# A change to a kernel

A Trainium2 kernel in Tile for eight cores. Each change is traced through the code before it is run; then its result is given, and at the end why.

## The inputs

From the reference program:

~~~python
kernel_name = 'mk_metaformer_d1_conv_nchw2048_r4_c02cf1'
_drawn_inputs = setup_float32
def setup_float32(seed: int=0):
    np.random.seed(seed)
    _w = jnp.asarray
    def _rec_inputs():
        import jax
        import jax.numpy as jnp
        _gk = jax.random.key(0)
        x = -0.0002221 + 1 * jax.random.normal(jax.random.fold_in(_gk, 1), (16, 512, 24, 8), jnp.float32)
        return x
    x = _rec_inputs()
    def _L0_conv_setup():
        import jax, jax.numpy as jnp
        from jax import lax
        import numpy as np
        B, C, H, W = (16, 512, 24, 8)
        CR = C // 8
        key = jax.random.key(0)
        k1, k2, k3, k4 = jax.random.split(key, 4)
        x = jax.random.normal(k1, (B, C, H, W), dtype=jnp.float32)
        fc1_w = jax.random.normal(k2, (CR, C), dtype=jnp.float32) * (1.0 / np.sqrt(C))
        fc2_w = jax.random.normal(k3, (C, CR), dtype=jnp.float32) * (1.0 / np.sqrt(CR))
        sa_w = jax.random.normal(k4, (1, 2, 7, 7), dtype=jnp.float32) * 0.1
        return {'x': x, 'fc1_w': fc1_w, 'fc2_w': fc2_w, 'sa_w': sa_w}
    _L0_conv_all = _L0_conv_setup()
    _L0_conv_in = {k: v for k, v in _L0_conv_all.items() if k in ('fc1_w', 'fc2_w', 'sa_w')}
    del _L0_conv_all
    def _L0_ffn_setup():
        import jax, jax.numpy as jnp
        import numpy as np
        EPS = 1e-05
        def _bitlinear(x, w):
            rms = jax.lax.rsqrt(jnp.maximum(jnp.mean(w * w), EPS))
            w_quant = jnp.clip(jnp.round(w * rms), -1.0, 1.0) / rms
            w_quant = jax.lax.stop_gradient(w_quant - w) + w
            scale = 127.0 / jnp.maximum(jnp.max(jnp.abs(x), axis=-1, keepdims=True), EPS)
            x_quant = jnp.clip(jnp.round(x * scale), -128.0, 127.0) / scale
            x_quant = jax.lax.stop_gradient(x_quant - x) + x
            return jnp.einsum('bsd,fd->bsf', x_quant, w_quant)
        key = jax.random.key(0)
        k1, k2, k3 = jax.random.split(key, 3)
        n_embd, d_ff = (512, 2048)
        B, S = (4, 512)
        x = jax.random.normal(k1, (B, S, n_embd), dtype=jnp.float32)
        w1 = jax.random.normal(k2, (d_ff, n_embd), dtype=jnp.float32) * 0.02
        w2 = jax.random.normal(k3, (n_embd, d_ff), dtype=jnp.float32) * 0.02
        return {'x': x, 'w1': w1, 'w2': w2}
    _L0_ffn_all = _L0_ffn_setup()
    _L0_ffn_in = {k: v for k, v in _L0_ffn_all.items() if k in ('w1', 'w2')}
    del _L0_ffn_all
    return {'x': x, 'L0_conv_fc1_w': _L0_conv_in['fc1_w'], 'L0_conv_fc2_w': _L0_conv_in['fc2_w'], 'L0_conv_sa_w': _L0_conv_in['sa_w'], 'L0_ffn_w1': _L0_ffn_in['w1'], 'L0_ffn_w2': _L0_ffn_in['w2']}
def setup_float32(seed=0):
    import zlib
    import numpy as np
    out = dict(_drawn_inputs(seed))
    spreads = {}
    factors = {}
    for name, (base, spread) in spreads.items():
        noise = np.random.default_rng([zlib.crc32(name.encode()), seed]).standard_normal(out[name].shape)
        drawn = base * np.exp(spread * noise) if base else spread * noise
        out[name] = jnp.asarray(drawn.astype(out[name].dtype))
    for name, factor in factors.items():
        out[name] = (out[name] * factor).astype(out[name].dtype)
    return out
def setup_inputs():
    return {k: jnp.asarray(v).astype(jnp.bfloat16) for k, v in setup_float32(0).items()}
~~~

## The kernel

This version passes the check below.

~~~python
import concourse.bass as bass
from concourse import mybir
from concourse.masks import make_identity
F32 = mybir.dt.float32
BF = mybir.dt.bfloat16
FP16 = mybir.dt.float16
ALU = mybir.AluOpType
ACT = mybir.ActivationFunctionType
AX = mybir.AxisListType
MAGIC = 1536.0
MESH = ("core_a", "core_b", "hbm")
PIECES = {0: [(0, 0, 128), (1, 0, 64)], 1: [(1, 64, 128), (2, 0, 128)]}
def input_shard_spec():
    return {
        "x": (MESH, None, None, None),
        "L0_ffn_w1": (MESH, None),
        "L0_ffn_w2": (None, MESH),
    }
def kernel(tc, ins, outs):
    nc = tc.nc
    x, fc1, fc2, saw = ins["x"], ins["L0_conv_fc1_w"], ins["L0_conv_fc2_w"], ins["L0_conv_sa_w"]
    w1, w2 = ins["L0_ffn_w1"], ins["L0_ffn_w2"]
    out = outs[0]
    V, S, T, G, SY = nc.vector, nc.scalar, nc.tensor, nc.gpsimd, nc.sync
    with (
        tc.sbuf_pool(name="const", bufs=1) as cp,
        tc.tile_pool(name="dram", bufs=1, space=bass.MemoryType.DRAM) as dp,
        tc.psum_pool(name="ps", bufs=1) as pp,
    ):
        def psA(shape, dt, name):
            return pp.tile(shape, dt, tag="A", bufs=4, name=name)
        def psT(shape, dt, name):
            return pp.tile(shape, dt, tag="T", bufs=2, name=name)
        def psB(shape, dt, name):
            return pp.tile(shape, dt, tag="B", bufs=1, name=name)
        def psM(shape, dt, name):
            return pp.tile(shape, dt, tag="M", bufs=1, name=name)
        def sb(shape, dt, name, bufs=None, tag=None):
            return cp.tile(shape, dt, name=name, tag=tag or name, bufs=bufs or 1)
        sumall = sb([1, 8, 2], F32, "sumall")
        w1all = sb([128, 8, 4, 256], BF, "w1all")
        w2all = sb([128, 8, 2, 512], BF, "w2all")
        gath = [sb([128, 8, 4, 192], BF, f"gath{b}") for b in range(2)]
        xs = sb([128, 4, 384], BF, "xs")
        xv = x.rearrange("b (p j) h w -> p b j (h w)", j=4)
        w1r = sb([128, 2, 512], BF, "w1r")
        w2r = sb([128, 4, 256], BF, "w2r")
        fc1r = sb([64, 512], BF, "fc1r")
        fc2r = sb([128, 4, 64], BF, "fc2r")
        sar = sb([1, 98], BF, "sar")
        SY.dma_start(out=xs[:, :, 0:192], in_=xv[:, 0])
        S.dma_start(out=w1r[:], in_=w1.rearrange("(i p) c -> p i c", i=2))
        SY.dma_start(out=xs[:, :, 192:384], in_=xv[:, 1])
        S.dma_start(out=w2r[:], in_=w2.rearrange("(p j) f -> p j f", j=4))
        SY.dma_start(out=sar[:], in_=saw.rearrange("a c h w -> a (c h w)"))
        SY.dma_start(out=fc1r[:], in_=fc1[:, :])
        SY.dma_start(out=fc2r[:], in_=fc2.rearrange("(p j) r -> p j r", j=4))
        idf = sb([128, 128], F32, "idf")
        make_identity(nc, idf[:])
        idb = sb([128, 128], BF, "idb")
        V.tensor_copy(idb[:], idf[:])
        idh = sb([128, 128], FP16, "idh")
        V.tensor_copy(idh[:], idf[:])
        rev = sb([96, 96], BF, "rev")
        G.memset(rev[:], 0.0)
        G.affine_select(out=rev[:], in_=rev[:], compare_op=ALU.not_equal, fill=1.0,
                        base=-95, pattern=[[1, 96]], channel_multiplier=1)
        ones = sb([128, 128], F32, "ones")
        V.memset(ones[:], 1.0)
        sel = sb([128, 3, 2], BF, "sel")
        V.memset(sel[:], 0.0)
        V.memset(sel[:, 0, 0:1], 1.0)
        V.memset(sel[0:64, 1, 0:1], 1.0)
        V.memset(sel[64:128, 1, 1:2], 1.0)
        V.memset(sel[:, 2, 1:2], 1.0)
        nhalf = sb([128, 1], F32, "nhalf")
        V.memset(nhalf[:], -0.5)
        phalf = sb([128, 2], F32, "phalf")
        V.memset(phalf[:], 0.5)
        NP = 47 * 15
        pad = sb([1, 2, 47, 15], BF, "pad")
        V.memset(pad[:], 0.0)
        sav = sar[:].rearrange("o (c h w) -> o c h w", c=2, h=7)
        for ch, scl in ((0, 1.0 / 1024.0), (1, 0.5)):
            V.tensor_scalar(out=pad[:, ch, 20:27, 4:11], in0=sav[:, ch], scalar1=scl, scalar2=None, op0=ALU.mult)
        pd = dp.tile([1, 2 * NP], BF, name="pd")
        SY.dma_start(out=pd[:], in_=pad[:].rearrange("o c a b -> o (c a b)"))
        thalf = []
        for hf in range(2):
            t = sb([96, 2, 360], BF, f"thalf{hf}")
            for ch in range(2):
                src = pd[0:1, 0:1].copy()
                src = bass.AP(tensor=src.tensor, offset=src.offset + ch * NP + hf * 12 * 15,
                              ap=[[15, 12], [1, 8], [1, 353]])
                SY.dma_start(out=t[:, ch, 0:353], in_=src)
            tcmp = sb([96, 2, 24, 8], BF, f"tcmp{hf}")
            G.tensor_copy(tcmp[:], t[:].rearrange("p c (h w) -> p c h w", w=15)[:, :, :, 0:8])
            thalf.append(tcmp[:].rearrange("p c h w -> p c (h w)"))
        tz = {}
        for name, b, prow, t0, nt, c0 in (("A", 0, 0, 0, 128, 0), ("B", 0, 0, 128, 64, 0),
                                          ("C", 1, 64, 0, 64, 64), ("D", 1, 0, 64, 128, 64)):
            tt = sb([128, 2, 256], BF, f"tz{name}")
            G.memset(tt[:], 0.0)
            pt = psT([128, 2, 192], BF, "tzp")
            for ch in range(2):
                for hf in range(2):
                    T.matmul(
                        pt[prow:prow + nt, ch, 96 * (1 - hf):96 * (1 - hf) + 96],
                        lhsT=thalf[hf][:, ch, t0:t0 + nt],
                        rhs=rev[:], is_transpose=True)
            V.tensor_copy(tt[prow:prow + nt, :, c0:c0 + 192], pt[prow:prow + nt, :, :])
            tz[name] = tt
        pt = psT([128, 4, 64], BF, "fc1p")
        for j in range(4):
            T.transpose(pt[:, j, :], fc1r[:, j:512:4], idb[0:64, 0:64])
        fc1T = sb([128, 4, 64], BF, "fc1T")
        S.copy(fc1T[:], pt[:])
        pt = psT([64, 4, 128], BF, "fc2p")
        for j in range(4):
            T.transpose(pt[:, j, :], fc2r[:, j, :], idb[:])
        fc2T = sb([64, 512], BF, "fc2T")
        S.copy(fc2T[:], pt[:].rearrange("p j c -> p (j c)"))
        cc_cm = tc.collective(
            replica_groups=[list(range(8))],
            shared_outs=[sumall[:], w1all[:], w2all[:], gath[0][:], gath[1][:]], sems=5)
        cc = cc_cm.__enter__()
        ssum = sb([128, 2], F32, "ssum")
        sq = sb([128, 1024], BF, "sq", bufs=2)
        S.activation(sq[:], w1r[:].rearrange("p i c -> p (i c)"), ACT.Square, accum_out=ssum[:, 0:1])
        sq = sb([128, 1024], BF, "sq", bufs=2)
        S.activation(sq[:], w2r[:].rearrange("p i c -> p (i c)"), ACT.Square, accum_out=ssum[:, 1:2])
        pm = psM([1, 2], F32, "pm_sum")
        T.matmul(pm[:], lhsT=ones[:, 0:1], rhs=ssum[:], start=True, stop=True)
        mysum = sb([1, 2], F32, "mysum")
        V.tensor_copy(mysum[:], pm[:])
        inc = cc.remote_dma_broadcast_einops(sumall[:], mysum[:], remote_sem=cc.sems[0], repeat="R p f -> S p R f")
        cc.wait_inc(cc.sems[0], inc, acquire=[sumall[:]])
        w1t = sb([128, 4, 256], BF, "w1t")
        pt = psT([128, 4, 256], BF, "w1p")
        for j in range(4):
            for i in range(2):
                T.transpose(pt[:, j, i * 128:(i + 1) * 128], w1r[:, i, j:512:4], idb[:])
        S.copy(w1t[:], pt[:])
        w2t = sb([128, 2, 512], BF, "w2t")
        pt = psT([128, 2, 512], BF, "w2p")
        for j in range(4):
            for i in range(2):
                T.transpose(pt[:, i, j * 128:(j + 1) * 128], w2r[:, j, i * 128:(i + 1) * 128], idb[:])
        S.copy(w2t[:], pt[:])
        pm = psM([128, 16], F32, "pm_bc")
        T.matmul(pm[:], lhsT=ones[0:1, :], rhs=sumall[:].rearrange("o r k -> o (r k)"), start=True, stop=True)
        gg = sb([128, 2], F32, "gg")
        V.tensor_reduce(gg[:], pm[:].rearrange("p (r k) -> p k r", k=2), axis=AX.X, op=ALU.add)
        V.tensor_scalar(out=gg[:], in0=gg[:], scalar1=1.0 / (2048 * 512), scalar2=1e-5, op0=ALU.mult, op1=ALU.max)
        gs = sb([128, 2], F32, "gs")
        G.tensor_tensor(out=gs[:], in0=gg[:], in1=phalf[:], op=ALU.pow)
        th = sb([128, 2, 2], F32, "th")
        V.tensor_scalar(out=th[:, 0, :], in0=gs[:], scalar1=0.5, scalar2=None, op0=ALU.mult)
        V.tensor_scalar(out=th[:, 1, :], in0=gs[:], scalar1=-0.5, scalar2=None, op0=ALU.mult)
        wq = []
        for k, (wt, allt, pat) in enumerate(((w1t, w1all, "R p j f -> S p R j f"), (w2t, w2all, "R p j f -> S p R j f"))):
            sh = list(wt.shape)
            pos = sb(sh, BF, f"wpos{k}")
            neg = sb(sh, BF, f"wneg{k}")
            q = sb(sh, BF, f"wq{k}")
            V.tensor_scalar(out=pos[:], in0=wt[:], scalar1=th[:, 0, k:k + 1], scalar2=None, op0=ALU.is_gt)
            V.tensor_scalar(out=neg[:], in0=wt[:], scalar1=th[:, 1, k:k + 1], scalar2=None, op0=ALU.is_lt)
            V.tensor_tensor(out=q[:], in0=pos[:], in1=neg[:], op=ALU.subtract)
            fl = allt[:].rearrange("p r a b -> p r (a b)")
            inc = cc.remote_dma_broadcast_einops(fl, q[:].rearrange("p a b -> p (a b)"),
                                                 remote_sem=cc.sems[1 + k], repeat="R p f -> S p R f")
            cc.wait_inc(cc.sems[1 + k], inc, acquire=[allt[:]])
        xt, xn = [], []
        pT = [pp.tile([128, 2, 384], BF, tag="A", bufs=4, name=f"xnT{h}") for h in range(2)]
        for c in range(3):
            px = psT([128, 512], BF, "xp")
            for j in range(4):
                T.transpose(px[:, j * 128:(j + 1) * 128], xs[:, j, c * 128:(c + 1) * 128], idb[:])
            xtc = sb([128, 512], BF, f"xt{c}")
            S.copy(xtc[:], px[:])
            st = sb([128, 6], F32, f"st{c}")
            V.bn_stats(st[:], px[:])
            mv = sb([128, 2], F32, f"mv{c}")
            V.bn_aggr(mv[:], st[:])
            V.tensor_scalar(out=mv[:, 1:2], in0=mv[:, 1:2], scalar1=1e-6, scalar2=None, op0=ALU.add)
            rs = sb([128, 1], F32, f"rs{c}")
            G.tensor_tensor(out=rs[:], in0=mv[:, 1:2], in1=nhalf[:], op=ALU.pow)
            xnc = sb([128, 512], BF, f"xn{c}")
            V.tensor_scalar(out=xnc[:], in0=xtc[:], scalar1=mv[:, 0:1], scalar2=rs[:], op0=ALU.subtract, op1=ALU.mult)
            for j in range(4):
                T.transpose(pT[j // 2][:, j % 2, c * 128:(c + 1) * 128], xnc[:, j * 128:(j + 1) * 128], idb[:])
            xt.append(xtc)
            xn.append(xnc)
        x1 = [sb([128, 512], BF, f"x1_{c}") for c in range(3)]
        y2 = [sb([128, 512], BF, f"y2_{c}") for c in range(3)]
        ssb = [sb([128, 2], BF, f"ssb{c}") for c in range(3)]
        for b in range(2):
            pool = sb([128, 4, 2], BF, f"pool{b}")
            pv = psM([128, 4], F32, "pm_avg")
            cs = [c for c, _, _ in PIECES[b]]
            for j in range(4):
                for n, c in enumerate(cs):
                    T.matmul(pv[:, j:j + 1], lhsT=xn[c][:, j * 128:(j + 1) * 128], rhs=sel[:, c, b:b + 1],
                             start=(n == 0), stop=(n == len(cs) - 1))
            S.mul(pool[:, :, 0], pv[:], 1.0 / 192.0)
            for h in range(2):
                V.tensor_reduce(pool[:, 2 * h:2 * h + 2, 1], pT[h][:, :, b * 192:(b + 1) * 192], axis=AX.X, op=ALU.max)
            ph = psM([64, 2], F32, "pm_h")
            for j in range(4):
                T.matmul(ph[:], lhsT=fc1T[:, j, :], rhs=pool[:, j, :], start=(j == 0), stop=(j == 3))
            hr = sb([64, 2], F32, f"hr{b}")
            V.tensor_scalar(out=hr[:], in0=ph[:], scalar1=0.0, scalar2=None, op0=ALU.max)
            hb = sb([64, 128], BF, f"hb{b}")
            V.tensor_scalar(out=hb[:], in0=ones[0:64, :], scalar1=hr[:, 0:1], scalar2=hr[:, 1:2], op0=ALU.mult, op1=ALU.add)
            pc = psA([128, 512], F32, "pca")
            T.matmul(pc[:], lhsT=hb[:], rhs=fc2T[:], start=True, stop=True)
            tca = sb([128, 512], BF, f"tca{b}")
            S.activation(tca[:], pc[:], ACT.Tanh, scale=0.5)
            acc = sb([128, 2], F32, f"acc{b}")
            for n, (c, p0, p1) in enumerate(PIECES[b]):
                V.scalar_tensor_tensor(out=y2[c][p0:p1, :], in0=tca[p0:p1, :], scalar=1.0, in1=xn[c][p0:p1, :],
                                       op0=ALU.add, op1=ALU.mult, accum_out=acc[p0:p1, n:n + 1])
                V.tensor_copy(ssb[c][p0:p1, 0:1], acc[p0:p1, n:n + 1])
                V.tensor_reduce(ssb[c][p0:p1, 1:2], y2[c][p0:p1, :], axis=AX.X, op=ALU.max)
            pg = psM([128, 2], F32, "pm_g")
            for n in range(2):
                k = 0
                for tn, (c, p0, p1) in zip("AB" if b == 0 else "CD", PIECES[b]):
                    for ch in range(2):
                        T.matmul(pg[:, n:n + 1], lhsT=tz[tn][p0:p1, ch, n * 128:(n + 1) * 128],
                                 rhs=ssb[c][p0:p1, ch:ch + 1], start=(k == 0), stop=(k == 3))
                        k += 1
            tg = sb([128, 2], F32, f"tg{b}")
            S.activation(tg[:], pg[:], ACT.Tanh, scale=0.5)
            V.tensor_scalar(out=tg[:], in0=tg[:], scalar1=0.25, scalar2=0.25, op0=ALU.mult, op1=ALU.add)
            for n, (c, p0, p1) in enumerate(PIECES[b]):
                V.scalar_tensor_tensor(out=x1[c][p0:p1, :], in0=y2[c][p0:p1, :], scalar=tg[p0:p1, n:n + 1],
                                       in1=xt[c][p0:p1, :], op0=ALU.mult, op1=ALU.add)
        w1v = w1all[:].rearrange("p r j f -> p j r f")
        oT = [sb([128, 4, 192], BF, f"oT{b}") for b in range(2)]
        for c in range(3):
            st = sb([128, 6], F32, f"st2{c}")
            V.bn_stats(st[:], x1[c][:])
            mv = sb([128, 2], F32, f"mv2{c}")
            V.bn_aggr(mv[:], st[:])
            V.tensor_scalar(out=mv[:, 1:2], in0=mv[:, 1:2], scalar1=1e-5, scalar2=None, op0=ALU.add)
            rs = sb([128, 1], F32, f"rs2{c}")
            G.tensor_tensor(out=rs[:], in0=mv[:, 1:2], in1=nhalf[:], op=ALU.pow)
            xc = sb([128, 512], BF, f"xc{c}")
            V.tensor_scalar(out=xc[:], in0=x1[c][:], scalar1=mv[:, 0:1], scalar2=None, op0=ALU.subtract)
            am = sb([128, 4], F32, f"am{c}")
            V.tensor_reduce(am[:, 0:1], xc[:], axis=AX.X, op=ALU.max, apply_absolute_value=True)
            V.tensor_scalar(out=am[:, 1:2], in0=am[:, 0:1], scalar1=rs[:], scalar2=1e-5, op0=ALU.mult, op1=ALU.max)
            V.reciprocal(am[:, 2:3], am[:, 1:2])
            V.tensor_scalar(out=am[:, 3:4], in0=am[:, 2:3], scalar1=rs[:], scalar2=127.0, op0=ALU.mult, op1=ALU.mult)
            q1 = sb([128, 512], FP16, f"q1{c}")
            V.tensor_scalar(out=q1[:], in0=xc[:], scalar1=am[:, 3:4], scalar2=MAGIC, op0=ALU.mult, op1=ALU.add)
            k1 = sb([128, 1], F32, f"k1{c}")
            V.tensor_scalar(out=k1[:], in0=am[:, 1:2], scalar1=gs[:, 0:1], scalar2=1.0 / 127.0, op0=ALU.mult, op1=ALU.mult)
            pq = psT([128, 4, 128], FP16, "q1p")
            for j in range(4):
                T.transpose(pq[:, j, :], q1[:, j * 128:(j + 1) * 128], idh[:])
            q1T = sb([128, 4, 128], BF, f"q1T{c}")
            V.tensor_scalar(out=q1T[:], in0=pq[:], scalar1=-MAGIC, scalar2=None, op0=ALU.add)
            h = sb([128, 2048], BF, f"h{c}")
            hm = sb([128, 8], F32, f"hm{c}")
            for n in range(4):
                pa = psA([128, 512], F32, "pa")
                for j in range(4):
                    T.matmul(pa[:], lhsT=q1T[:, j, :], rhs=w1v[:, j, 2 * n:2 * n + 2, :], start=(j == 0), stop=(j == 3))
                S.activation(h[:, n * 512:(n + 1) * 512], pa[:], ACT.Gelu, scale=k1[:])
                V.tensor_reduce(hm[:, n:n + 1], h[:, n * 512:(n + 1) * 512], axis=AX.X, op=ALU.max, apply_absolute_value=True)
            V.tensor_reduce(hm[:, 4:5], hm[:, 0:4], axis=AX.X, op=ALU.max)
            V.tensor_scalar(out=hm[:, 5:6], in0=hm[:, 4:5], scalar1=1e-5, scalar2=1.0 / 127.0, op0=ALU.max, op1=ALU.mult)
            V.reciprocal(hm[:, 6:7], hm[:, 5:6])
            V.tensor_scalar(out=hm[:, 7:8], in0=hm[:, 5:6], scalar1=gs[:, 1:2], scalar2=None, op0=ALU.mult)
            q2 = sb([128, 2048], FP16, f"q2{c}")
            V.tensor_scalar(out=q2[:], in0=h[:], scalar1=hm[:, 6:7], scalar2=MAGIC, op0=ALU.mult, op1=ALU.add)
            q2T = sb([128, 16, 128], BF, f"q2T{c}")
            for hf in range(2):
                pq = psT([128, 8, 128], FP16, "q2p")
                for k in range(8):
                    T.transpose(pq[:, k, :], q2[:, (hf * 8 + k) * 128:(hf * 8 + k + 1) * 128], idh[:])
                if hf == 0:
                    S.activation(q2T[:, 0:8, :], pq[:], ACT.Copy, bias=-MAGIC)
                else:
                    V.tensor_scalar(out=q2T[:, 8:16, :], in0=pq[:], scalar1=-MAGIC, scalar2=None, op0=ALU.add)
            po = psB([128, 512], F32, "po")
            for k in range(16):
                T.matmul(po[:], lhsT=q2T[:, k, :], rhs=w2all[:, k // 2, k % 2, :], start=(k == 0), stop=(k == 15))
            o = sb([128, 512], BF, f"o{c}")
            V.scalar_tensor_tensor(out=o[:], in0=po[:], scalar=hm[:, 7:8], in1=x1[c][:], op0=ALU.mult, op1=ALU.add)
            pq = psT([128, 4, 128], BF, "op")
            for j in range(4):
                T.transpose(pq[:, j, :], o[:, j * 128:(j + 1) * 128], idb[:])
            if c == 0:
                S.copy(oT[0][:, :, 0:128], pq[:])
            elif c == 1:
                S.copy(oT[0][:, :, 128:192], pq[:, :, 0:64])
                S.copy(oT[1][:, :, 0:64], pq[:, :, 64:128])
            else:
                S.copy(oT[1][:, :, 64:192], pq[:])
            if c >= 1:
                b = c - 1
                inc = cc.remote_dma_broadcast_einops(
                    gath[b][:].rearrange("p r j t -> p r (j t)"), oT[b][:].rearrange("p j t -> p (j t)"),
                    remote_sem=cc.sems[3 + b], repeat="R p f -> S p R f")
                cc.wait_inc(cc.sems[3 + b], inc, acquire=[gath[b][:]])
        cc_cm.__exit__(None, None, None)
        ov = out.rearrange("(r b) (p j) h w -> b p r (j h w)", b=2, j=4)
        for b in range(2):
            SY.dma_start(out=ov[b], in_=gath[b][:].rearrange("p r j t -> p r (j t)"))
~~~

## The check

Each version is built for the chip and then run in the instruction-level simulator with its race detector on. The run must end, and the outputs must be finite and agree with the reference within bounds. A version can fail by a data race, a semaphore race, a deadlock, NaN or inf, wrong values, a read of memory that it has not written, or a refusal by the build. The simulator fills memory that was never written with NaN and refuses most reads of bytes that still belong to an earlier tile. Tile gives a tile its slot at its first write; tiles of one tag take their slots in the order in which the code first writes them, while other ready work may be reordered; a deadlock over slots is found when the kernel is built. The race detector takes semaphore waits and drains, with what follows from them, as order. Queue order serves between TensorE's matmuls and transposes, except in the row-tile case below; on another engine it does not order a compute instruction's write after an earlier compute instruction's read, whatever the distance. It also counts as data races, when nothing orders them, two engines on one PSUM bank and 32-partition quadrant, reads included; two matmuls from different row tiles of one tiling mode into one bank and quadrant; and two Pool instructions in which different Q7 cores both read or both write the same 16 partitions, the cores being counted from each operand's start partition. A wait on an engine's compute instruction covers its earlier compute instructions. Most reads of SBUF or PSUM bytes last written under another tensor's name are refused, padding included.

## Change 1, to the kernel above

~~~diff
--- before.py
+++ after.py
@@ -1,5 +1,10 @@
 import concourse.bass as bass
 from concourse import mybir
+from concourse.libnrt import (
+    PhysicalAddress,
+    get_dma_mask_from_physical,
+    logical_to_physical_core_id,
+)
 from concourse.masks import make_identity
 F32 = mybir.dt.float32
 BF = mybir.dt.bfloat16
@@ -35,26 +40,38 @@
             return pp.tile(shape, dt, tag="B", bufs=1, name=name)
         def psM(shape, dt, name):
             return pp.tile(shape, dt, tag="M", bufs=1, name=name)
-        def sb(shape, dt, name, bufs=None, tag=None):
-            return cp.tile(shape, dt, name=name, tag=tag or name, bufs=bufs or 1)
+        def sb(shape, dt, name):
+            return cp.tile(shape, dt, name=name, tag=name, bufs=1)
         sumall = sb([1, 8, 2], F32, "sumall")
         w1all = sb([128, 8, 4, 256], BF, "w1all")
         w2all = sb([128, 8, 2, 512], BF, "w2all")
-        gath = [sb([128, 8, 4, 192], BF, f"gath{b}") for b in range(2)]
-        xs = sb([128, 4, 384], BF, "xs")
+        gath = [sb([128, 8, 768], BF, "gath0"), sb([128, 8, 384], BF, "gath1a"), sb([128, 8, 384], BF, "gath1b")]
+        xs = sb([128, 2, 4, 192], BF, "xs")
         xv = x.rearrange("b (p j) h w -> p b j (h w)", j=4)
         w1r = sb([128, 2, 512], BF, "w1r")
         w2r = sb([128, 4, 256], BF, "w2r")
         fc1r = sb([64, 512], BF, "fc1r")
         fc2r = sb([128, 4, 64], BF, "fc2r")
-        sar = sb([1, 98], BF, "sar")
-        SY.dma_start(out=xs[:, :, 0:192], in_=xv[:, 0])
+        pad = sb([94, 15], BF, "pad")
+        V.memset(pad[:], 0.0)
         S.dma_start(out=w1r[:], in_=w1.rearrange("(i p) c -> p i c", i=2))
-        SY.dma_start(out=xs[:, :, 192:384], in_=xv[:, 1])
-        S.dma_start(out=w2r[:], in_=w2.rearrange("(p j) f -> p j f", j=4))
-        SY.dma_start(out=sar[:], in_=saw.rearrange("a c h w -> a (c h w)"))
-        SY.dma_start(out=fc1r[:], in_=fc1[:, :])
+        SY.dma_start(out=w2r[:], in_=w2.rearrange("(p j) f -> p j f", j=4))
+        S.dma_start(out=xs[:, 0], in_=xv[:, 0])
+        SY.dma_start(out=xs[:, 1], in_=xv[:, 1])
+        for ch in range(2):
+            G.dma_start(out=pad[ch * 47 + 20:ch * 47 + 27, 4:11], in_=saw[0, ch])
+        S.dma_start(out=fc1r[:], in_=fc1[:, :])
         SY.dma_start(out=fc2r[:], in_=fc2.rearrange("(p j) r -> p j r", j=4))
+        cc_cm = tc.collective(
+            replica_groups=[list(range(8))],
+            shared_outs=[sumall[:], w1all[:], w2all[:], *[g[:] for g in gath]], sems=6)
+        cc = cc_cm.__enter__()
+        ones = sb([128, 128], F32, "ones")
+        V.memset(ones[:], 1.0)
+        nhalf = sb([128, 1], F32, "nhalf")
+        V.memset(nhalf[:], -0.5)
+        phalf = sb([128, 2], F32, "phalf")
+        V.memset(phalf[:], 0.5)
         idf = sb([128, 128], F32, "idf")
         make_identity(nc, idf[:])
         idb = sb([128, 128], BF, "idb")
@@ -65,76 +82,53 @@
         G.memset(rev[:], 0.0)
         G.affine_select(out=rev[:], in_=rev[:], compare_op=ALU.not_equal, fill=1.0,
                         base=-95, pattern=[[1, 96]], channel_multiplier=1)
-        ones = sb([128, 128], F32, "ones")
-        V.memset(ones[:], 1.0)
         sel = sb([128, 3, 2], BF, "sel")
         V.memset(sel[:], 0.0)
         V.memset(sel[:, 0, 0:1], 1.0)
         V.memset(sel[0:64, 1, 0:1], 1.0)
         V.memset(sel[64:128, 1, 1:2], 1.0)
         V.memset(sel[:, 2, 1:2], 1.0)
-        nhalf = sb([128, 1], F32, "nhalf")
-        V.memset(nhalf[:], -0.5)
-        phalf = sb([128, 2], F32, "phalf")
-        V.memset(phalf[:], 0.5)
-        NP = 47 * 15
-        pad = sb([1, 2, 47, 15], BF, "pad")
-        V.memset(pad[:], 0.0)
-        sav = sar[:].rearrange("o (c h w) -> o c h w", c=2, h=7)
-        for ch, scl in ((0, 1.0 / 1024.0), (1, 0.5)):
-            V.tensor_scalar(out=pad[:, ch, 20:27, 4:11], in0=sav[:, ch], scalar1=scl, scalar2=None, op0=ALU.mult)
-        pd = dp.tile([1, 2 * NP], BF, name="pd")
-        SY.dma_start(out=pd[:], in_=pad[:].rearrange("o c a b -> o (c a b)"))
-        thalf = []
-        for hf in range(2):
-            t = sb([96, 2, 360], BF, f"thalf{hf}")
-            for ch in range(2):
-                src = pd[0:1, 0:1].copy()
-                src = bass.AP(tensor=src.tensor, offset=src.offset + ch * NP + hf * 12 * 15,
-                              ap=[[15, 12], [1, 8], [1, 353]])
-                SY.dma_start(out=t[:, ch, 0:353], in_=src)
-            tcmp = sb([96, 2, 24, 8], BF, f"tcmp{hf}")
-            G.tensor_copy(tcmp[:], t[:].rearrange("p c (h w) -> p c h w", w=15)[:, :, :, 0:8])
-            thalf.append(tcmp[:].rearrange("p c h w -> p c (h w)"))
-        tz = {}
-        for name, b, prow, t0, nt, c0 in (("A", 0, 0, 0, 128, 0), ("B", 0, 0, 128, 64, 0),
-                                          ("C", 1, 64, 0, 64, 64), ("D", 1, 0, 64, 128, 64)):
-            tt = sb([128, 2, 256], BF, f"tz{name}")
-            G.memset(tt[:], 0.0)
-            pt = psT([128, 2, 192], BF, "tzp")
-            for ch in range(2):
-                for hf in range(2):
-                    T.matmul(
-                        pt[prow:prow + nt, ch, 96 * (1 - hf):96 * (1 - hf) + 96],
-                        lhsT=thalf[hf][:, ch, t0:t0 + nt],
-                        rhs=rev[:], is_transpose=True)
-            V.tensor_copy(tt[prow:prow + nt, :, c0:c0 + 192], pt[prow:prow + nt, :, :])
-            tz[name] = tt
-        pt = psT([128, 4, 64], BF, "fc1p")
-        for j in range(4):
-            T.transpose(pt[:, j, :], fc1r[:, j:512:4], idb[0:64, 0:64])
-        fc1T = sb([128, 4, 64], BF, "fc1T")
-        S.copy(fc1T[:], pt[:])
-        pt = psT([64, 4, 128], BF, "fc2p")
-        for j in range(4):
-            T.transpose(pt[:, j, :], fc2r[:, j, :], idb[:])
-        fc2T = sb([64, 512], BF, "fc2T")
-        S.copy(fc2T[:], pt[:].rearrange("p j c -> p (j c)"))
-        cc_cm = tc.collective(
-            replica_groups=[list(range(8))],
-            shared_outs=[sumall[:], w1all[:], w2all[:], gath[0][:], gath[1][:]], sems=5)
-        cc = cc_cm.__enter__()
         ssum = sb([128, 2], F32, "ssum")
-        sq = sb([128, 1024], BF, "sq", bufs=2)
+        sq = sb([128, 1024], BF, "sq")
         S.activation(sq[:], w1r[:].rearrange("p i c -> p (i c)"), ACT.Square, accum_out=ssum[:, 0:1])
-        sq = sb([128, 1024], BF, "sq", bufs=2)
-        S.activation(sq[:], w2r[:].rearrange("p i c -> p (i c)"), ACT.Square, accum_out=ssum[:, 1:2])
+        sq2 = sb([128, 1024], BF, "sq2")
+        w2f = w2r[:].rearrange("p i c -> p (i c)")
+        V.scalar_tensor_tensor(out=sq2[:], in0=w2f, scalar=1.0, in1=w2f, op0=ALU.mult, op1=ALU.mult,
+                               accum_out=ssum[:, 1:2])
         pm = psM([1, 2], F32, "pm_sum")
         T.matmul(pm[:], lhsT=ones[:, 0:1], rhs=ssum[:], start=True, stop=True)
         mysum = sb([1, 2], F32, "mysum")
         V.tensor_copy(mysum[:], pm[:])
         inc = cc.remote_dma_broadcast_einops(sumall[:], mysum[:], remote_sem=cc.sems[0], repeat="R p f -> S p R f")
         cc.wait_inc(cc.sems[0], inc, acquire=[sumall[:]])
+        def tok_views(c):
+            if c == 0:
+                return [(slice(0, 128), xs[:, 0, :, 0:128])]
+            if c == 2:
+                return [(slice(0, 128), xs[:, 1, :, 64:192])]
+            return [(slice(0, 64), xs[:, 0, :, 128:192]), (slice(64, 128), xs[:, 1, :, 0:64])]
+        xt, xn = [], []
+        pT = [pp.tile([128, 2, 384], BF, tag="A", bufs=4, name=f"xnT{h}") for h in range(2)]
+        for c in range(3):
+            px = psT([128, 512], BF, "xp")
+            for j in range(4):
+                for psl, v in tok_views(c):
+                    T.transpose(px[psl, j * 128:(j + 1) * 128], v[:, j, :], idb[:])
+            st = sb([128, 6], F32, f"st{c}")
+            V.bn_stats(st[:], px[:])
+            xtc = sb([128, 512], BF, f"xt{c}")
+            S.copy(xtc[:], px[:])
+            mv = sb([128, 2], F32, f"mv{c}")
+            V.bn_aggr(mv[:], st[:])
+            V.tensor_scalar(out=mv[:, 1:2], in0=mv[:, 1:2], scalar1=1e-6, scalar2=None, op0=ALU.add)
+            rs = sb([128, 1], F32, f"rs{c}")
+            G.tensor_tensor(out=rs[:], in0=mv[:, 1:2], in1=nhalf[:], op=ALU.pow)
+            xnc = sb([128, 512], BF, f"xn{c}")
+            V.tensor_scalar(out=xnc[:], in0=xtc[:], scalar1=mv[:, 0:1], scalar2=rs[:], op0=ALU.subtract, op1=ALU.mult)
+            for j in range(4):
+                T.transpose(pT[j // 2][:, j % 2, c * 128:(c + 1) * 128], xnc[:, j * 128:(j + 1) * 128], idb[:])
+            xt.append(xtc)
+            xn.append(xnc)
         w1t = sb([128, 4, 256], BF, "w1t")
         pt = psT([128, 4, 256], BF, "w1p")
         for j in range(4):
@@ -157,8 +151,7 @@
         th = sb([128, 2, 2], F32, "th")
         V.tensor_scalar(out=th[:, 0, :], in0=gs[:], scalar1=0.5, scalar2=None, op0=ALU.mult)
         V.tensor_scalar(out=th[:, 1, :], in0=gs[:], scalar1=-0.5, scalar2=None, op0=ALU.mult)
-        wq = []
-        for k, (wt, allt, pat) in enumerate(((w1t, w1all, "R p j f -> S p R j f"), (w2t, w2all, "R p j f -> S p R j f"))):
+        def ternary(k, wt, allt):
             sh = list(wt.shape)
             pos = sb(sh, BF, f"wpos{k}")
             neg = sb(sh, BF, f"wneg{k}")
@@ -170,31 +163,50 @@
             inc = cc.remote_dma_broadcast_einops(fl, q[:].rearrange("p a b -> p (a b)"),
                                                  remote_sem=cc.sems[1 + k], repeat="R p f -> S p R f")
             cc.wait_inc(cc.sems[1 + k], inc, acquire=[allt[:]])
-        xt, xn = [], []
-        pT = [pp.tile([128, 2, 384], BF, tag="A", bufs=4, name=f"xnT{h}") for h in range(2)]
-        for c in range(3):
-            px = psT([128, 512], BF, "xp")
-            for j in range(4):
-                T.transpose(px[:, j * 128:(j + 1) * 128], xs[:, j, c * 128:(c + 1) * 128], idb[:])
-            xtc = sb([128, 512], BF, f"xt{c}")
-            S.copy(xtc[:], px[:])
-            st = sb([128, 6], F32, f"st{c}")
-            V.bn_stats(st[:], px[:])
-            mv = sb([128, 2], F32, f"mv{c}")
-            V.bn_aggr(mv[:], st[:])
-            V.tensor_scalar(out=mv[:, 1:2], in0=mv[:, 1:2], scalar1=1e-6, scalar2=None, op0=ALU.add)
-            rs = sb([128, 1], F32, f"rs{c}")
-            G.tensor_tensor(out=rs[:], in0=mv[:, 1:2], in1=nhalf[:], op=ALU.pow)
-            xnc = sb([128, 512], BF, f"xn{c}")
-            V.tensor_scalar(out=xnc[:], in0=xtc[:], scalar1=mv[:, 0:1], scalar2=rs[:], op0=ALU.subtract, op1=ALU.mult)
-            for j in range(4):
-                T.transpose(pT[j // 2][:, j % 2, c * 128:(c + 1) * 128], xnc[:, j * 128:(j + 1) * 128], idb[:])
-            xt.append(xtc)
-            xn.append(xnc)
+        ternary(0, w1t, w1all)
+        pt = psT([128, 4, 64], BF, "fc1p")
+        for j in range(4):
+            T.transpose(pt[:, j, :], fc1r[:, j:512:4], idb[0:64, 0:64])
+        fc1T = sb([128, 4, 64], BF, "fc1T")
+        S.copy(fc1T[:], pt[:])
+        pt = psT([64, 4, 128], BF, "fc2p")
+        for j in range(4):
+            T.transpose(pt[:, j, :], fc2r[:, j, :], idb[:])
+        fc2T = sb([64, 512], BF, "fc2T")
+        S.copy(fc2T[:], pt[:].rearrange("p j c -> p (j c)"))
+        NP = 47 * 15
+        pd = dp.tile([94, 15], BF, name="pd")
+        G.dma_start(out=pd[:], in_=pad[:])
+        thalf = []
+        for hf in range(2):
+            t = sb([96, 2, 360], BF, f"thalf{hf}")
+            for ch in range(2):
+                src = pd[0:1, 0:1]
+                src = bass.AP(tensor=src.tensor, offset=src.offset + ch * NP + hf * 12 * 15,
+                              ap=[[15, 12], [1, 8], [1, 353]])
+                SY.dma_start(out=t[:, ch, 0:353], in_=src)
+            tcmp = sb([96, 2, 24, 8], BF, f"tcmp{hf}")
+            G.tensor_copy(tcmp[:], t[:].rearrange("p c (h w) -> p c h w", w=15)[:, :, :, 0:8])
+            thalf.append(tcmp[:].rearrange("p c h w -> p c (h w)"))
+        tz = {}
+        for name, b, prow, t0, nt, c0 in (("A", 0, 0, 0, 128, 0), ("B", 0, 0, 128, 64, 0),
+                                          ("C", 1, 64, 0, 64, 64), ("D", 1, 0, 64, 128, 64)):
+            tt = sb([128, 2, 256], BF, f"tz{name}")
+            V.memset(tt[:, :, 192 * (1 - b):192 * (1 - b) + 64], 0.0)
+            pt = psT([128, 2, 192], BF, "tzp")
+            for ch in range(2):
+                for hf in range(2):
+                    T.matmul(
+                        pt[prow:prow + nt, ch, 96 * (1 - hf):96 * (1 - hf) + 96],
+                        lhsT=thalf[hf][:, ch, t0:t0 + nt], rhs=rev[:], is_transpose=True)
+            S.copy(tt[prow:prow + nt, :, c0:c0 + 192], pt[prow:prow + nt, :, :])
+            tz[name] = tt
         x1 = [sb([128, 512], BF, f"x1_{c}") for c in range(3)]
-        y2 = [sb([128, 512], BF, f"y2_{c}") for c in range(3)]
-        ssb = [sb([128, 2], BF, f"ssb{c}") for c in range(3)]
-        for b in range(2):
+        xsum = [sb([128, 1], F32, f"xsum{c}") for c in range(3)]
+        yy = [sb([128, 512], BF, f"yy_{c}") for c in range(3)]
+        xnT = sb([128, 4, 384], BF, "xnT")
+        def attention(b):
+            bs = slice(b * 192, (b + 1) * 192)
             pool = sb([128, 4, 2], BF, f"pool{b}")
             pv = psM([128, 4], F32, "pm_avg")
             cs = [c for c, _, _ in PIECES[b]]
@@ -204,7 +216,9 @@
                              start=(n == 0), stop=(n == len(cs) - 1))
             S.mul(pool[:, :, 0], pv[:], 1.0 / 192.0)
             for h in range(2):
-                V.tensor_reduce(pool[:, 2 * h:2 * h + 2, 1], pT[h][:, :, b * 192:(b + 1) * 192], axis=AX.X, op=ALU.max)
+                V.tensor_reduce(pool[:, 2 * h:2 * h + 2, 1], pT[h][:, :, bs], axis=AX.X, op=ALU.max)
+            for h in range(2):
+                S.copy(xnT[:, 2 * h:2 * h + 2, bs], pT[h][:, :, bs])
             ph = psM([64, 2], F32, "pm_h")
             for j in range(4):
                 T.matmul(ph[:], lhsT=fc1T[:, j, :], rhs=pool[:, j, :], start=(j == 0), stop=(j == 3))
@@ -216,40 +230,58 @@
             T.matmul(pc[:], lhsT=hb[:], rhs=fc2T[:], start=True, stop=True)
             tca = sb([128, 512], BF, f"tca{b}")
             S.activation(tca[:], pc[:], ACT.Tanh, scale=0.5)
-            acc = sb([128, 2], F32, f"acc{b}")
+            V.tensor_scalar(out=tca[:], in0=tca[:], scalar1=1.0, scalar2=None, op0=ALU.add)
+            pk = psM([128, 4], F32, "pm_col")
+            for j in range(4):
+                T.matmul(pk[:, j:j + 1], lhsT=fc2T[:, j * 128:(j + 1) * 128], rhs=hb[:, 0:1], start=True, stop=True)
+            cak = sb([128, 4], BF, f"cak{b}")
+            S.activation(cak[:], pk[:], ACT.Tanh, scale=0.5)
+            cak2 = sb([128, 4], BF, f"cak2{b}")
+            V.tensor_scalar(out=cak2[:], in0=cak[:], scalar1=0.5, scalar2=0.5, op0=ALU.mult, op1=ALU.add)
+            psv = psM([128, 2], F32, "pm_sv")
+            ssb = sb([128, 2, 2], BF, f"ssb{b}")
+            if b == 0:
+                cols = [(0, 0, 128), (1, 128, 256)]
+            else:
+                cols = [(0, 128, 256), (1, 256, 384)]
+            for n, k0, k1_ in cols:
+                for j in range(4):
+                    T.matmul(psv[:, n:n + 1], lhsT=xnT[:, j, k0:k1_], rhs=cak2[:, j:j + 1], start=(j == 0), stop=(j == 3))
+            S.mul(ssb[:, 0, :], psv[:], 1.0 / 512.0)
             for n, (c, p0, p1) in enumerate(PIECES[b]):
-                V.scalar_tensor_tensor(out=y2[c][p0:p1, :], in0=tca[p0:p1, :], scalar=1.0, in1=xn[c][p0:p1, :],
-                                       op0=ALU.add, op1=ALU.mult, accum_out=acc[p0:p1, n:n + 1])
-                V.tensor_copy(ssb[c][p0:p1, 0:1], acc[p0:p1, n:n + 1])
-                V.tensor_reduce(ssb[c][p0:p1, 1:2], y2[c][p0:p1, :], axis=AX.X, op=ALU.max)
+                V.tensor_tensor_reduce(out=yy[c][p0:p1, :], in0=tca[p0:p1, :], in1=xn[c][p0:p1, :], scale=0.5,
+                                       scalar=-3.0e38, op0=ALU.mult, op1=ALU.max,
+                                       accum_out=ssb[p0:p1, 1, n:n + 1])
             pg = psM([128, 2], F32, "pm_g")
             for n in range(2):
                 k = 0
-                for tn, (c, p0, p1) in zip("AB" if b == 0 else "CD", PIECES[b]):
+                for pn, (tn, (c, p0, p1)) in enumerate(zip("AB" if b == 0 else "CD", PIECES[b])):
                     for ch in range(2):
                         T.matmul(pg[:, n:n + 1], lhsT=tz[tn][p0:p1, ch, n * 128:(n + 1) * 128],
-                                 rhs=ssb[c][p0:p1, ch:ch + 1], start=(k == 0), stop=(k == 3))
+                                 rhs=ssb[p0:p1, ch, pn:pn + 1], start=(k == 0), stop=(k == 3))
                         k += 1
             tg = sb([128, 2], F32, f"tg{b}")
             S.activation(tg[:], pg[:], ACT.Tanh, scale=0.5)
-            V.tensor_scalar(out=tg[:], in0=tg[:], scalar1=0.25, scalar2=0.25, op0=ALU.mult, op1=ALU.add)
+            V.tensor_scalar(out=tg[:], in0=tg[:], scalar1=0.5, scalar2=0.5, op0=ALU.mult, op1=ALU.add)
             for n, (c, p0, p1) in enumerate(PIECES[b]):
-                V.scalar_tensor_tensor(out=x1[c][p0:p1, :], in0=y2[c][p0:p1, :], scalar=tg[p0:p1, n:n + 1],
-                                       in1=xt[c][p0:p1, :], op0=ALU.mult, op1=ALU.add)
+                V.scalar_tensor_tensor(out=x1[c][p0:p1, :], in0=yy[c][p0:p1, :], scalar=tg[p0:p1, n:n + 1],
+                                       in1=xt[c][p0:p1, :], op0=ALU.mult, op1=ALU.add, accum_out=xsum[c][p0:p1, :])
         w1v = w1all[:].rearrange("p r j f -> p j r f")
         oT = [sb([128, 4, 192], BF, f"oT{b}") for b in range(2)]
-        for c in range(3):
-            st = sb([128, 6], F32, f"st2{c}")
-            V.bn_stats(st[:], x1[c][:])
-            mv = sb([128, 2], F32, f"mv2{c}")
-            V.bn_aggr(mv[:], st[:])
-            V.tensor_scalar(out=mv[:, 1:2], in0=mv[:, 1:2], scalar1=1e-5, scalar2=None, op0=ALU.add)
-            rs = sb([128, 1], F32, f"rs2{c}")
-            G.tensor_tensor(out=rs[:], in0=mv[:, 1:2], in1=nhalf[:], op=ALU.pow)
+        q1T, q2T, hm = [None] * 3, [None] * 3, [None] * 3
+        def norm2(c):
+            mn = sb([128, 1], F32, f"mn{c}")
+            V.tensor_scalar(out=mn[:], in0=xsum[c][:], scalar1=1.0 / 512.0, scalar2=None, op0=ALU.mult)
             xc = sb([128, 512], BF, f"xc{c}")
-            V.tensor_scalar(out=xc[:], in0=x1[c][:], scalar1=mv[:, 0:1], scalar2=None, op0=ALU.subtract)
+            V.tensor_scalar(out=xc[:], in0=x1[c][:], scalar1=mn[:], scalar2=None, op0=ALU.subtract)
+            sqc = sb([128, 512], BF, f"sqc{c}")
+            vs = sb([128, 2], F32, f"vs{c}")
+            S.activation(sqc[:], xc[:], ACT.Square, accum_out=vs[:, 0:1])
             am = sb([128, 4], F32, f"am{c}")
             V.tensor_reduce(am[:, 0:1], xc[:], axis=AX.X, op=ALU.max, apply_absolute_value=True)
+            V.tensor_scalar(out=vs[:, 1:2], in0=vs[:, 0:1], scalar1=1.0 / 512.0, scalar2=1e-5, op0=ALU.mult, op1=ALU.add)
+            rs = sb([128, 1], F32, f"rs2{c}")
+            G.tensor_tensor(out=rs[:], in0=vs[:, 1:2], in1=nhalf[:], op=ALU.pow)
             V.tensor_scalar(out=am[:, 1:2], in0=am[:, 0:1], scalar1=rs[:], scalar2=1e-5, op0=ALU.mult, op1=ALU.max)
             V.reciprocal(am[:, 2:3], am[:, 1:2])
             V.tensor_scalar(out=am[:, 3:4], in0=am[:, 2:3], scalar1=rs[:], scalar2=127.0, op0=ALU.mult, op1=ALU.mult)
@@ -260,53 +292,98 @@
             pq = psT([128, 4, 128], FP16, "q1p")
             for j in range(4):
                 T.transpose(pq[:, j, :], q1[:, j * 128:(j + 1) * 128], idh[:])
-            q1T = sb([128, 4, 128], BF, f"q1T{c}")
-            V.tensor_scalar(out=q1T[:], in0=pq[:], scalar1=-MAGIC, scalar2=None, op0=ALU.add)
+            t = sb([128, 4, 128], BF, f"q1T{c}")
+            S.activation(t[:], pq[:], ACT.Copy, bias=-MAGIC)
+            q1T[c] = (t, k1)
+        def mm1(c):
+            t, k1 = q1T[c]
             h = sb([128, 2048], BF, f"h{c}")
-            hm = sb([128, 8], F32, f"hm{c}")
+            hm[c] = sb([128, 8], F32, f"hm{c}")
+            m = hm[c]
             for n in range(4):
                 pa = psA([128, 512], F32, "pa")
                 for j in range(4):
-                    T.matmul(pa[:], lhsT=q1T[:, j, :], rhs=w1v[:, j, 2 * n:2 * n + 2, :], start=(j == 0), stop=(j == 3))
+                    T.matmul(pa[:], lhsT=t[:, j, :], rhs=w1v[:, j, 2 * n:2 * n + 2, :], start=(j == 0), stop=(j == 3))
                 S.activation(h[:, n * 512:(n + 1) * 512], pa[:], ACT.Gelu, scale=k1[:])
-                V.tensor_reduce(hm[:, n:n + 1], h[:, n * 512:(n + 1) * 512], axis=AX.X, op=ALU.max, apply_absolute_value=True)
-            V.tensor_reduce(hm[:, 4:5], hm[:, 0:4], axis=AX.X, op=ALU.max)
-            V.tensor_scalar(out=hm[:, 5:6], in0=hm[:, 4:5], scalar1=1e-5, scalar2=1.0 / 127.0, op0=ALU.max, op1=ALU.mult)
-            V.reciprocal(hm[:, 6:7], hm[:, 5:6])
-            V.tensor_scalar(out=hm[:, 7:8], in0=hm[:, 5:6], scalar1=gs[:, 1:2], scalar2=None, op0=ALU.mult)
+                V.tensor_reduce(m[:, n:n + 1], h[:, n * 512:(n + 1) * 512], axis=AX.X, op=ALU.max, apply_absolute_value=True)
+            V.tensor_reduce(m[:, 4:5], m[:, 0:4], axis=AX.X, op=ALU.max)
+            V.tensor_scalar(out=m[:, 5:6], in0=m[:, 4:5], scalar1=1e-5, scalar2=1.0 / 127.0, op0=ALU.max, op1=ALU.mult)
+            V.reciprocal(m[:, 6:7], m[:, 5:6])
+            V.tensor_scalar(out=m[:, 7:8], in0=m[:, 5:6], scalar1=gs[:, 1:2], scalar2=None, op0=ALU.mult)
             q2 = sb([128, 2048], FP16, f"q2{c}")
-            V.tensor_scalar(out=q2[:], in0=h[:], scalar1=hm[:, 6:7], scalar2=MAGIC, op0=ALU.mult, op1=ALU.add)
-            q2T = sb([128, 16, 128], BF, f"q2T{c}")
+            for hf in range(2):
+                hs = slice(hf * 1024, (hf + 1) * 1024)
+                V.tensor_scalar(out=q2[:, hs], in0=h[:, hs], scalar1=m[:, 6:7], scalar2=MAGIC, op0=ALU.mult, op1=ALU.add)
+            t2 = sb([128, 16, 128], BF, f"q2T{c}")
             for hf in range(2):
                 pq = psT([128, 8, 128], FP16, "q2p")
                 for k in range(8):
                     T.transpose(pq[:, k, :], q2[:, (hf * 8 + k) * 128:(hf * 8 + k + 1) * 128], idh[:])
                 if hf == 0:
-                    S.activation(q2T[:, 0:8, :], pq[:], ACT.Copy, bias=-MAGIC)
+                    S.activation(t2[:, 0:8, :], pq[:], ACT.Copy, bias=-MAGIC)
                 else:
-                    V.tensor_scalar(out=q2T[:, 8:16, :], in0=pq[:], scalar1=-MAGIC, scalar2=None, op0=ALU.add)
-            po = psB([128, 512], F32, "po")
-            for k in range(16):
-                T.matmul(po[:], lhsT=q2T[:, k, :], rhs=w2all[:, k // 2, k % 2, :], start=(k == 0), stop=(k == 15))
+                    V.tensor_scalar(out=t2[:, 8:16, :], in0=pq[:], scalar1=-MAGIC, scalar2=None, op0=ALU.add)
+            q2T[c] = t2
+        def send(k, src, sem):
+            ov = out.rearrange("(r b) (p j) h w -> b p r (j h w)", b=2, j=4)
+            if k == 0:
+                dst = ov[0]
+            else:
+                dst = ov[1][:, :, (k - 1) * 384:k * 384]
+            for arm in tc.SwitchCoreId([mybir.EngineType.Pool, mybir.EngineType.SP], n=256):
+                node = arm.node_id_4
+                rank = arm.logical % 8
+                home = arm.logical - rank
+                phys = [logical_to_physical_core_id(home + r, node, trn_type="TRN2") for r in range(8)]
+                masks = [get_dma_mask_from_physical(p, phys[0]) for p in phys]
+                if rank == 0:
+                    cc.wait_entry_barrier(synchronizes=[gath[k][:]])
+                    total = sum(bin(m).count("1") for m in masks[1:])
+                    cc.wait_inc(sem, total, acquire=[gath[k][:]])
+                    SY.dma_start(out=dst[:, 0, :], in_=src)
+                    SY.dma_start(out=dst[:, 1:8, :], in_=gath[k][:, 1:8, :])
+                else:
+                    pa = PhysicalAddress.from_phys(phys[0], node_id=node)
+                    cc.remote_dma(gath[k][:, rank, :], src, remote_sem=sem, pid=pa.pnc, routing_id=pa.rid,
+                                  dma_engine_mask=masks[rank])
+        def mm2(c):
             o = sb([128, 512], BF, f"o{c}")
-            V.scalar_tensor_tensor(out=o[:], in0=po[:], scalar=hm[:, 7:8], in1=x1[c][:], op0=ALU.mult, op1=ALU.add)
-            pq = psT([128, 4, 128], BF, "op")
-            for j in range(4):
-                T.transpose(pq[:, j, :], o[:, j * 128:(j + 1) * 128], idb[:])
-            if c == 0:
-                S.copy(oT[0][:, :, 0:128], pq[:])
-            elif c == 1:
-                S.copy(oT[0][:, :, 128:192], pq[:, :, 0:64])
-                S.copy(oT[1][:, :, 0:64], pq[:, :, 64:128])
-            else:
-                S.copy(oT[1][:, :, 64:192], pq[:])
-            if c >= 1:
-                b = c - 1
-                inc = cc.remote_dma_broadcast_einops(
-                    gath[b][:].rearrange("p r j t -> p r (j t)"), oT[b][:].rearrange("p j t -> p (j t)"),
-                    remote_sem=cc.sems[3 + b], repeat="R p f -> S p R f")
-                cc.wait_inc(cc.sems[3 + b], inc, acquire=[gath[b][:]])
+            for hf in range(2):
+                cs_ = slice(hf * 256, (hf + 1) * 256)
+                if c < 2:
+                    if hf:
+                        continue
+                    cs_ = slice(0, 512)
+                w = cs_.stop - cs_.start
+                po = (psB if hf == 0 else psM)([128, w], F32, "po")
+                for k in range(16):
+                    T.matmul(po[:], lhsT=q2T[c][:, k, :], rhs=w2all[:, k // 2, k % 2, cs_], start=(k == 0), stop=(k == 15))
+                V.scalar_tensor_tensor(out=o[:, cs_], in0=po[:], scalar=hm[c][:, 7:8], in1=x1[c][:, cs_], op0=ALU.mult, op1=ALU.add)
+                nj = w // 128
+                j0 = cs_.start // 128
+                pq = psT([128, nj, 128], BF, "op")
+                for j in range(nj):
+                    T.transpose(pq[:, j, :], o[:, (j0 + j) * 128:(j0 + j + 1) * 128], idb[:])
+                js = slice(j0, j0 + nj)
+                if c == 0:
+                    S.copy(oT[0][:, :, 0:128], pq[:])
+                elif c == 1:
+                    S.copy(oT[0][:, :, 128:192], pq[:, :, 0:64])
+                    S.copy(oT[1][:, :, 0:64], pq[:, :, 64:128])
+                    send(0, oT[0][:].rearrange("p j t -> p (j t)"), cc.sems[3])
+                else:
+                    S.copy(oT[1][:, js, 64:192], pq[:])
+                    send(1 + hf, oT[1][:, js, :].rearrange("p j t -> p (j t)"), cc.sems[4 + hf])
+        attention(0)
+        norm2(0)
+        ternary(1, w2t, w2all)
+        mm1(0)
+        attention(1)
+        norm2(1)
+        mm1(1)
+        mm2(0)
+        norm2(2)
+        mm1(2)
+        mm2(1)
+        mm2(2)
         cc_cm.__exit__(None, None, None)
-        ov = out.rearrange("(r b) (p j) h w -> b p r (j h w)", b=2, j=4)
-        for b in range(2):
-            SY.dma_start(out=ov[b], in_=gath[b][:].rearrange("p r j t -> p r (j t)"))
~~~

### Trace

1. Hunks in order.
   - Imports: three `libnrt` names, used in `send`.
   - `sb` loses `bufs` and `tag`. `gath` becomes three tiles ([128,8,768], then two of [128,8,384]). `xs` becomes [128,2,4,192]. `sar` goes; `pad` becomes [94,15], filled by Pool DMA. The collective opens earlier, with `sems=6`.
   - `ones`, `nhalf`, `phalf` move up. The w2 square sum moves to the Vector engine (`sq2`).
   - The token transposes move before the weights and use `tok_views`.
   - The weight loop becomes `ternary(k, wt, allt)`. The fc and `tz` set-up moves after `ternary(0)`, with `pd` [94,15] and a partial memset of `tt`.
   - `attention(b)`: new `xnT`, `pk`, `cak`, `cak2`, `psv`, `ssb` per batch, `yy`, `xsum`.
   - `norm2`, `mm1`, `mm2`, `send`: the feed-forward is split, and the output is gathered on rank 0 only.

2. Does `pad` keep its meaning without the scales 1/1024 and 0.5? The new channel 0 is `S.mul(ssb[:, 0, :], psv[:], 1.0 / 512.0)` over sigmoid weights, `cak2` = 0.5·tanh + 0.5, so it is a true mean. Channel 1 is the max of 0.5·(tanh+1)·xn, through `scale=0.5`. Raw weights fit both. The gate becomes 0.5·tanh + 0.5 with `yy` already halved, so x1 has the same value as before. The scaling closes.

3. Do the `pd` views stay inside? NP = 705. The last start is 705 + 180 + 11·15 + 7 = 1057, plus 352 gives 1409, the last of 94·15 = 1410 elements. `t[:, ch, 0:353]` is written, and the compact view reads up to 23·15 + 7 = 352. Both are in bounds. The zeros come from `V.memset(pad[:], 0.0)`, which Tile orders before the two Pool DMAs.

4. `tz` with the partial memset. For b = 0 columns 192:256 are zeroed and c0 = 0 covers 0:192. For b = 1 columns 0:64 are zeroed and c0 = 64 covers 64:256. Only rows `prow:prow+nt` receive the copy, and the gate matmuls read `tz[tn][p0:p1, ...]`: A 0:128, B 0:64, C 64:128, D 0:128. These equal the written rows, so every byte read has a writer.

5. `tok_views(1)` transposes [128,64] views into `px[0:64]` and `px[64:128]`. Columns 0:64 of batch 1 become tokens 192:256, as in the old flat `xs` layout. The output partition starts, 0 and 64, are legal column tiles. Each pair shares the contraction rows 0 to 127, so they are not different row tiles. c = 0 and c = 2 take 0:128 and 64:192. The tokens stay aligned.

6. PSUM pools. Tags A 4, T 2, B 1, M 1 make 8 banks. The two `xnT{h}` tiles hold two A slots until `attention(1)`, whose `V.tensor_reduce` and `S.copy` of `pT` need no later A tile, so `pa` of `mm1(0)` can go on with the remaining slots. In tag M the order inside `attention` is `pm_avg`, `pm_h`, `pm_col`, `pm_sv`, `pm_g`, each read before the next is first written. `pm_col` holds four single-matmul groups and `pm_sv` holds two groups one after the other, so no accumulation group is open while another starts. No slot cycle shows.

7. The new `xnT`, [128,4,384]. Who writes it? Only `S.copy(xnT[:, 2 * h:2 * h + 2, bs], pT[h][:, :, bs])` with `bs = slice(b * 192, (b + 1) * 192)`. In `attention(0)` this fills columns 0:192 for j = 0..3 (h = 0 gives 0:2, h = 1 gives 2:4). Columns 192:384 are filled in `attention(1)`.

   Who reads it? `T.matmul(psv[:, n:n + 1], lhsT=xnT[:, j, k0:k1_], ...)`. For b = 0, `cols = [(0, 0, 128), (1, 128, 256)]`:
   - n = 0, every j: columns 0:128, all written.
   - n = 1, j = 0: columns 128:256. Columns 128:192 are written; columns 192:256 are not.
   - n = 1, j = 3: the same 64 columns are missing.

   For b = 1: columns 128:256 and 256:384, written by both copies together.

8. Could something else cover columns 192:256 before the read? `xnT` is created by `sb([128, 4, 384], BF, "xnT")` with no memset, and its tag is its own with one slot, so no earlier tile gave it contents. The only other writer is the copy in `attention(1)`, called after `attention(0)`, `norm2(0)`, `ternary(1, ...)` and `mm1(0)`.

   Could the scheduler move that copy forward? It follows the matmul in program order and overlaps its columns, so Tile holds it as a write after a read. Every schedule therefore reads these bytes unwritten.

9. Is the read harmless because its results go unused? `psv[64:128, 1]` is built from the missing columns. For piece n = 1 of batch 0, (1, 0, 64), the gate matmul takes only `ssb[0:64, 0, 1]`, so the extra rows never reach the output. Yet the matmul itself reads never-written SBUF, four times, and `S.mul(ssb[:, 0, :], psv[:], ...)` reads the resulting 64 rows. The check names a read of memory that was not written as a failure in its own right, and the fill is NaN. Unused results do not rescue it.

10. Remaining operands, briefly. `tensor_tensor_reduce` puts its accumulator in the bf16 `ssb` with a max, which picks a value and sums nothing; no printed line refuses it. The `V.scalar_tensor_tensor` squaring accumulates into fp32 `ssum`. `xsum[1]` is filled by rows 0:64 in `attention(0)` and 64:128 in `attention(1)`, and `norm2(1)` comes after both. `norm2(0)` reads only c = 0.

11. `send`: rank 0 waits for the sum of mask bits of ranks 1 to 7 on a semaphore of its own (3, 4, 5), then stores `src` and `gath[k][:, 1:8, :]`; row 0 of `gath` is never read. The column ranges 0:384 and 384:768 match `js` 0:2 and 2:4. Only rank 0 writes `out`. Whether the check looks at other cores' outputs, and how many increments `remote_dma` posts per mask bit, are not printed and the Trainium skill does not say.

12. Weighing. The read of `xnT[:, j, 128:256]` in `attention(0)` is certain on every schedule and comes well before any `send`. The doubts of step 11 come later and are open. The forecast is a failure by reading never-written memory, which may be reported through its NaN fill.

Verdict before the run: it reads memory that it has not written, or goes out of bounds (chance of passing: 5 in 100).

### Result

The version read memory that it had not written, or went out of bounds.

~~~text
concourse.bass_interp.WorkerFailure: Worker process crashed during simulation: 1 (exit code 1), 2 (exit code 1), 3 (exit code 1), 5 (exit code 1), 6 (exit code 1), 7 (exit code 1), 8 (exit code 1)
Worker 1 raised RuntimeError: Attempt to read data for sbuf tensor xnT_336 (id: 72) accessed memory that's partially uninitialized
(The other workers' errors are in this exception's `raised`, and on stderr.)
~~~

## Trying a fix

Steps 7 to 9 found it. "xnT_336" is the SBUF tile `xnT`; "partially uninitialized" fits the `psv` matmuls of `attention(0)` on columns 128:256, of which 192:256 lack a writer. Zeroing those columns beforehand keeps the full 128-row product, which `S.mul` reads whole.

~~~diff
--- before.py
+++ after.py
@@ -206,4 +206,5 @@
         yy = [sb([128, 512], BF, f"yy_{c}") for c in range(3)]
         xnT = sb([128, 4, 384], BF, "xnT")
+        V.memset(xnT[:, :, 192:256], 0.0)
         def attention(b):
             bs = slice(b * 192, (b + 1) * 192)
~~~

Columns 0:192 come from the first copies and 192:256 from the memset, so all bytes read in `attention(0)` have a writer. The zeros reach only `ssb[64:128, 0, 1]`, which no gate matmul reads. Tile orders the later overwrite after memset and matmuls. No space is added. The main risk is the gather in `send`, whose increment count and single writing rank the first failure may have hidden. Chance of passing: 75 in 100.

The patched version passed the check.

The run confirms that these bytes were the only fault the check finds; the patched version was not run on a chip. The patch cures the fault that the message names, since the bytes now have a writer before `attention(0)` reads them. The zeros change no value that reaches the output. It gives up no part of the change. The `send` risk of the forecast did not come about in the check.

## Why change 1 failed

The rule is the check's: most reads of memory the version has not written fail, whether or not their result is used, and so does this matmul's.

Before the change there was no `xnT`. The channel sum came from `accum_out=acc[p0:p1, n:n + 1]`, and `ssb[c][p0:p1, 0:1]` took only the rows of its own piece, so this sum read no rows of the other batch. The matmul for `pv` did read all 128 rows of `xn[1]`, but every one of them was written by then, and `sel` gave the other batch's rows weight zero.

On a chip the stale columns would reach only rows 64:128 of `psv[:, 1]` and `ssb[:, 0, 1]`. Batch 0 reads `ssb[0:64, ch, 1]` for that piece, and each stationary column yields its own output row, so by the code only the checker objects (not run).

The trace in hindsight. The forecast of the trace was right. Steps 7 and 8 decided it. Step 9 rightly set the unused rows apart from the check's rule; had the read been let through, NaN would have stayed in those rows.

Recounted: 1409 as the last element of 1410 in step 3, eight banks in step 6, and 64 missing columns for each j all hold. A statement of step 11 is false, without bearing on the verdict: it has rank 0 wait and then make both stores. By default `cc.wait_inc` only declares that the count will come and holds no engine, so only the store that reads `gath[k][:, 1:8, :]`, the buffer in `acquire=`, waits for it; the store of `src` does not.

Step 11 left open the posts per mask bit and whether other cores' outputs are checked. The failing result does not reach them; the patched version, which leaves `send` as it was, shows that the check accepts the announced count and the stores on rank 0 only. Step 10's bf16 accumulator is likewise accepted there.

To carry over. When a staging tile is filled per batch in column ranges and read in fixed 128-column blocks, compare each read's end with the columns written so far, even where the extra rows of the result are never used.
